# A change to a kernel

A Trainium2 kernel in raw Bass. Each change is traced through the code before it is run; then its result is given, and at the end why.

## The kernel

This version passes the check below. Parts that the changes do not touch are left out, as marked.

~~~python
from contextlib import ExitStack
import concourse.bass as bass
from concourse import mybir
ALU = mybir.AluOpType
ACT = mybir.ActivationFunctionType
AX = mybir.AxisListType
F32 = mybir.dt.float32
BF16 = mybir.dt.bfloat16
C, IMG, P, S, D = 3, 224, 16, 8, 192
G = (IMG - P) // S + 1
BG = IMG // S
TXT = 77
NH, HD = 12, 16
NEXP, SLOTS, HID = 8, 4, 24
NS = NEXP * SLOTS
N = G * G + 1 + TXT
NT = 7
GR = 4
TG = GR * G
TGL = G * G - (NT - 1) * TG
TX = 7
TS = TG + TX
TL = N - (NT - 1) * TS
NP = N + 1
HF = NP // 2
KB = 6
KR = KB * HD
KS = KR + 2
NG = NH // 4
UNITS = NG * NT
TILES = UNITS * 4
Q_PARTS = (0, 0, 1, 1, 0, 2)
K_PARTS = (0, 1, 0, 1, 2, 0)
LN_EPS, L2_EPS = 1e-5, 1e-6
LIMIT = 36.0
ERF_NUM = (0.00022905065861350646, 0.0034082910107109506, 0.050955695062380861, 0.18520832239976145,
           1.128379143519084)
ERF_DEN = (-1.1791602954361697e-7, 0.000023547966471313185, 0.0010179625278914885, 0.014070470171167667,
           0.11098505178285362, 0.49746925110067538, 1.0)
ERF_MAX = 3.7439211627767994
PER = dict(
    x_loaded=48, txt_loaded=32, a_filled=21, a_drained=21, a_chain=2, bound_chain=3, flag_ready=1, flag_seen=3, ln1_pool=2, xn_ready=1,
    hi_ready=8, r_ready=8, mid_ready=4, parts_ready=4, parts_written_0=32, parts_written_1=32,
    group_loaded_0=192, group_loaded_1=192, group_loaded_2=192, m_loaded=384, shift_written=16,
    shift_loaded_0=16, shift_loaded_1=16, shift_loaded_2=16, s_filled=84, exp_done=84, pv_done=21, o_bcast=3, o_guess=6, o_chain=6, o_ready=3,
    m_filled=86, m_drained=84, m_chain=2, shift_ready=1,
    c_filled=21, c_drained=21, c_chain=25, ln2_pool=8, x2_ready=1, disp_exp=1, comb_exp=1, diag_ready=1,
    hidden_ready=1, out_written=80,
)
def early_fusion(nc, B, t, scr_parts, scr_shift, out):
    with ExitStack() as ctx:
        def sb(name, shape, dt=F32):
            return ctx.enter_context(nc.sbuf_tensor(name, shape, dt))
        sem = {name: ctx.enter_context(nc.semaphore(name)) for name in PER}
        params_loaded = ctx.enter_context(nc.semaphore("params_loaded"))
        cls_placed = ctx.enter_context(nc.semaphore("cls_placed"))
        setup_dve = ctx.enter_context(nc.semaphore("setup_dve"))
        setup_pool = ctx.enter_context(nc.semaphore("setup_pool"))
        setup_done = ctx.enter_context(nc.semaphore("setup_done"))
# ... lines 60 to 82 left out
        xn = sb("xn", [TL, NT, D])
        xnT = sb("xnT", [97, 2, NP])
        st = sb("st", [TL, NT, 6])
        mv = sb("mv", [TL, NT, 2])
        ve = sb("ve", [TL, 8])
        rstd = sb("rstd", [TL, 8])
# ... lines 89 to 102 left out
        probs = sb("probs", [TL, 2, 4, NP])
        den = sb("den", [128, NP])
        rec = sb("rec", [128, NP])
        oT = sb("oT", [128, NG, NP])
        h2 = sb("h2", [TL, NT, D])
        x2 = sb("x2", [TL, NT, D])
        x2T = sb("x2T", [96, 2, NP])
        st2 = sb("st2", [TL, NT, 6])
        mv2 = sb("mv2", [TL, NT, 2])
# ... lines 112 to 135 left out
        ps_s = ctx.enter_context(nc.psum_tensor("ps_s", [128, 2, 2, 512], F32))
        ps_o = ctx.enter_context(nc.psum_tensor("ps_o", [128, 2, 512], F32))
        ps_a = ctx.enter_context(nc.psum_tensor("ps_a", [128, 512], F32))
        ps_c = ctx.enter_context(nc.psum_tensor("ps_c", [128, 512], F32))
        def upto(name, image, count):
            value = image * PER[name] + count
            return max(value, 0) if isinstance(value, int) else value
        def rows(tile):
            return TL if tile == NT - 1 else TS
        a_slot = [0, 1, 2, 3] + [5, 6, 7, 8] + list(range(9, 17)) + [17, 17, 18, 19, 20]
        a_at = {slot: [k for k, at in enumerate(a_slot) if at == slot] for slot in range(UNITS)}
        v_fill = {16: 0, 18: 1, 19: 2, 20: 3}
        c_slot = [0, 1, 2, 3] + [5, 6, 7, 8] + [9, 10, 10, 12, 12, 13, 14, 15, 16] + [17, 18, 19, 20]
        c_at = {slot: [k for k, at in enumerate(c_slot) if at == slot] for slot in range(UNITS)}
        pairs = [(0, 1), (2, 3), (4, 5), (6,)]
        quads = [(half, ts) for half in range(2) for ts in ((0, 1, 2, 3), (4, 5, 6))]
        block = ctx.enter_context(nc.Block())
        @block.sync
        def _(sp):
            load = lambda dst, src: sp.dma_start(dst, src).then_inc(params_loaded, 16)
            load(w_conv[:], t["w_conv"])
            load(w_qk[:], t["w_qk"])
# ... lines 158 to 172 left out
            def load_x(a):
                sp.wait_ge(sem["a_filled"], upto("a_filled", a - 1, 4))
                src = t["x"][bass.ds(a, 1)].rearrange("a s p n -> p (a s) n")
                sp.dma_start(xa[:], src[0:128]).then_inc(sem["x_loaded"], 16)
                sp.dma_start(xb[0:64], src[128:192, 0]).then_inc(sem["x_loaded"], 16)
                sp.dma_start(xb[64:128], src[128:192, 1]).then_inc(sem["x_loaded"], 16)
            def load_txt(a, half):
                if not isinstance(a, int) or a >= 2:
                    sp.wait_ge(sem["c_drained"], upto("c_drained", a - 2, 4))
                src = t["txt"][bass.ds(a, 1)].rearrange("a n d -> (a n) d")
                sp.dma_start(h[TG:TS, half, 0:NT - 1, :],
                             src[0:TX * (NT - 1)].rearrange("(t r) d -> r t d", r=TX)).then_inc(sem["txt_loaded"], 16)
                sp.dma_start(h[TGL + 1:TL, half, NT - 1, :], src[TX * (NT - 1):]).then_inc(sem["txt_loaded"], 16)
            def write_parts(a):
                for c in range(4):
# ... lines 188 to 198 left out
            def load_shift(g, half):
                sp.dma_start(Qs[KR:KS, half], scr_shift[:, 4 * g:4 * g + 4])\
                    .then_inc(sem[f"shift_loaded_{g}"], 16)
            def load_for_maxima(a, half):
                for g in (1, 2):
                    if g == 1:
                        sp.wait_ge(sem["s_filled"], upto("s_filled", a, 0))
                    else:
                        sp.wait_ge(sem["m_filled"], upto("m_filled", a, 56))
# ... lines 208 to 213 left out
            def store(c):
                dst = out[bass.ds(c, 1)].rearrange("a n d -> (a n) d")
                sp.wait_ge(sem["c_drained"], upto("c_drained", c, 21))
                put = lambda d, s: sp.dma_start(d, s).then_inc(sem["out_written"], 16)
                put(dst[1:1 + TG * (NT - 1)].rearrange("(t p) d -> p t d", p=TG), y[0:TG, 0:NT - 1])
                put(dst[1 + TG * (NT - 1):1 + G * G], y[0:TGL, NT - 1])
# ... lines 220 to 224 left out
            for half in range(2):
                sp.dma_start(h[TGL:TGL + 1, half, NT - 1, :], cls[0:1, 0, :]).then_inc(cls_placed, 16)
            def step(i, prep, att, fin, parity, ahead=True):
                if att:
                    sp.wait_ge(sem["s_filled"], upto("s_filled", i, 0))
                    sp.wait_ge(sem["m_filled"], upto("m_filled", i, 84))
                    sp.wait_ge(sem["shift_written"], upto("shift_written", i, 16))
                    load_group(1, 1 - parity, "group_loaded_1")
                    load_shift(1, 1 - parity)
                if prep:
                    load_txt(i + 1, 1 - parity)
                    if ahead:
                        load_x(i + 2)
                if att:
                    sp.wait_ge(sem["s_filled"], upto("s_filled", i, 28))
                    load_group(2, parity, "group_loaded_2")
                    load_shift(2, parity)
                if prep:
                    write_parts(i + 1)
                    sp.wait_ge(sem["s_filled"], upto("s_filled", i, 56))
                    for c in range(2):
                        sp.wait_ge(sem[f"parts_written_{c}"], upto(f"parts_written_{c}", i + 1, 32))
                    load_group(0, 1 - parity, "group_loaded_0")
                if prep:
                    sp.wait_ge(sem["flag_ready"], upto("flag_ready", i + 1, 1))
                    sp.sem_inc(sem["flag_seen"], 1)
                    with sp.If(sp.value_load(flag[0:1, 1 - parity:2 - parity]) > 0):
                        load_for_maxima(i + 1, parity)
                        send_shift(i + 1, 1 - parity)
                    with sp.Else():
                        sp.sem_inc(sem["m_loaded"], PER["m_loaded"])
                        sp.dma_start(scr_shift, t["no_shift"]).then_inc(sem["shift_written"], 16)
                        sp.dma_start(Qs[KR:KS, 1 - parity], t["no_shift"][:, 0:4]).then_inc(sem["shift_loaded_0"], 16)
                if fin:
                    store(i - 1)
# ... lines 260 to 268 left out
            sp.wait_ge(sem["out_written"], PER["out_written"] * B)
        @block.tensor
        def _(pe):
            mm = nc.tensor.matmul
            def prepare(a, k, half):
                bank = ps_a
                pe.wait_ge(sem["a_drained"], upto("a_drained", a, k))
                if k < 4:
                    if k == 0:
                        pe.wait_ge(sem["x_loaded"], upto("x_loaded", a, 48))
                    for n, tile in enumerate(pairs[k]):
                        g = 3 if tile == NT - 1 else GR
                        r0 = GR * tile
                        o = bank[0:g * G, n * D:n * D + D]
                        for q, (dr, dc) in enumerate(((0, 0), (0, 1), (1, 0), (1, 1))):
                            last = mm(o, xa[:, dc, G * (r0 + dr):G * (r0 + dr + g)], w_conv[:, q],
                                      start=(q == 0), stop=False, skip_group_check=True)
                        for dr in range(2):
                            last = mm(o, xb[:, G * (r0 + dr):G * (r0 + dr + g)], w_conv[:, 4 + dr],
                                      start=False, stop=(dr == 1), skip_group_check=True)
                    last.then_inc(sem["a_filled"], 1)
                elif k < 8:
                    if k == 4:
                        pe.wait_ge(sem["xn_ready"], upto("xn_ready", a, 1))
                    hf, tiles = quads[k - 4]
                    for n, tile in enumerate(tiles):
                        last = nc.tensor.transpose(bank[0:96, n * TS:n * TS + rows(tile)],
                                                   xn[0:rows(tile), tile, 96 * hf:96 * hf + 96],
                                                   ident[0:rows(tile), 0:rows(tile)])
                    last.then_inc(sem["a_filled"], 1)
                elif k < 16:
                    c, hf = divmod(k - 8, 2)
                    for kk in range(2):
                        last = mm(bank[0:96, 0:HF], w_qk[:, kk, 96 * c:96 * c + 96], xnT[0:96, kk, hf * HF:hf * HF + HF],
                                  start=(kk == 0), stop=(kk == 1))
                    last.then_inc(sem["a_filled"], 1)
                elif k == 17:
                    pe.wait_ge(sem["bound_chain"], upto("bound_chain", a, 3))
                    for c in range(2):
                        last = mm(bank[0:1, 6 * c:6 * c + 6], bound[:, c:c + 1], head_rows[:], start=True, stop=True,
                                  skip_group_check=True)
                    last.then_inc(sem["a_filled"], 1)
                else:
                    for n, tile in enumerate(pairs[v_fill[k]]):
                        for kk in range(2):
                            kp = 96 + kk
                            last = mm(bank[0:TL, n * D:n * D + D], xnT[0:kp, kk, TS * tile:TS * tile + TL],
                                      w_v[0:kp, kk], start=(kk == 0), stop=(kk == 1), skip_group_check=True)
                    last.then_inc(sem["a_filled"], 1)
            def finish(c, k):
                bank = ps_c
                pe.wait_ge(sem["c_drained"], upto("c_drained", c, k))
                if k < 4:
                    if k == 0:
                        pe.wait_ge(sem["o_ready"], upto("o_ready", c, 3))
                    for n, tile in enumerate(pairs[k]):
                        for g in range(NG):
                            last = mm(bank[0:TL, n * D:n * D + D], oT[:, g, TS * tile:TS * tile + TL], w_p[:, g],
                                      start=(g == 0), stop=(g == NG - 1), skip_group_check=True)
                elif k < 8:
                    if k == 4:
                        pe.wait_ge(sem["x2_ready"], upto("x2_ready", c, 1))
                    hf, tiles = quads[k - 4]
                    for n, tile in enumerate(tiles):
                        last = nc.tensor.transpose(bank[0:96, n * TS:n * TS + rows(tile)],
                                                   x2[0:rows(tile), tile, 96 * hf:96 * hf + 96],
                                                   ident[0:rows(tile), 0:rows(tile)])
                elif k < 10:
                    hf = k - 8
                    for kk in range(2):
                        last = mm(bank[0:NS, 0:HF], slots[:, kk], x2T[:, kk, hf * HF:hf * HF + HF],
                                  start=(kk == 0), stop=(kk == 1))
                elif k == 10:
                    for tile in range(NT):
                        for kk in range(2):
                            last = mm(bank[0:TL, tile * NS:tile * NS + NS], x2T[:, kk, TS * tile:TS * tile + TL],
                                      slots[:, kk], start=(kk == 0), stop=(kk == 1), skip_group_check=True)
                elif k == 11:
                    pe.wait_ge(sem["diag_ready"], upto("diag_ready", c, 1))
                    for tile in range(NT):
                        last = mm(bank[0:TL, tile * NS:tile * NS + NS], lT[:, TS * tile:TS * tile + TL], diag[:],
                                  start=True, stop=True, skip_group_check=True)
                elif k < 14:
                    pe.wait_ge(sem["comb_exp"], upto("comb_exp", c, 1))
                    for n, tile in enumerate(quads[k - 12][1]):
                        last = nc.tensor.transpose(bank[0:NS, n * TS:n * TS + rows(tile)], lc[0:rows(tile), tile],
                                                   ident[0:rows(tile), 0:rows(tile)])
                elif k == 14:
                    for hf in range(2):
                        for tile in range(NT):
                            m = rows(tile)
                            last = mm(bank[0:96, hf * NS:hf * NS + NS], x2[0:m, tile, 96 * hf:96 * hf + 96],
                                      disp[0:m, tile], start=(tile == 0), stop=(tile == NT - 1), skip_group_check=True)
                elif k == 15:
                    for m in range(2):
                        for kk in range(2):
                            last = mm(bank[0:96, m * NS:m * NS + NS], w_down[:, kk, 96 * m:96 * m + 96], xt[:, kk],
                                      start=(kk == 0), stop=(kk == 1), skip_group_check=True)
                elif k == 16:
                    pe.wait_ge(sem["hidden_ready"], upto("hidden_ready", c, 1))
                    for m in range(2):
                        last = mm(bank[0:NS, 0:D], hm[:, m], w_up[:, m], start=(m == 0), stop=(m == 1))
                else:
                    for n, tile in enumerate(pairs[k - 17]):
                        last = mm(bank[0:TL, n * D:n * D + D], cT[:, TS * tile:TS * tile + TL], yt[:],
                                  start=True, stop=True, skip_group_check=True)
                last.then_inc(sem["c_filled"], 1)
            def scores(b, unit, heads, half):
                g, tile = divmod(unit, NT)
                for j in heads:
                    n = 4 * unit + j
                    pe.wait_ge(sem["exp_done"], upto("exp_done", b, n - 1))
                    if tile == 0 and j == 0:
                        pe.wait_ge(sem[f"group_loaded_{g}"], upto(f"group_loaded_{g}", b, 192))
                        pe.wait_ge(sem[f"shift_loaded_{g}"], upto(f"shift_loaded_{g}", b, 16))
                    for hf in range(2):
                        last = mm(ps_s[0:rows(tile), n % 2, hf, 0:HF], Ks[:, (half + g) % 2, j, TS * tile:TS * tile + rows(tile)],
                                  Qs[:, (half + g) % 2, j, hf * HF:hf * HF + HF], start=True, stop=True)
                    last.then_inc(sem["s_filled"], 1)
            def weigh(b, unit, half):
                g, tile = divmod(unit, NT)
                m = rows(tile)
                pe.wait_ge(sem["exp_done"], upto("exp_done", b, 4 * unit + 4))
                if unit == 0:
                    pe.wait_ge(sem["a_drained"], upto("a_drained", b, 21))
                if tile == 0:
                    pe.wait_ge(sem["o_ready"], upto("o_ready", b, g))
                for hf in range(2):
                    for j in range(4):
                        last = mm(ps_o[32 * j:32 * j + HD + 1, hf, 0:HF], v[0:m, half, tile, 4 * g + j],
                                  probs[0:m, (half + unit) % 2, j, hf * HF:hf * HF + HF],
                                  start=(tile == 0), stop=(tile == NT - 1), tile_position=(0, 32 * j))
                last.then_inc(sem["pv_done"], 1)
            def maxima(a, half):
                pe.wait_ge(sem["group_loaded_0"], upto("group_loaded_0", a, 192))
                for head in range(NH):
                    g, j = divmod(head, 4)
                    if j == 0 and g:
                        pe.wait_ge(sem["m_loaded"], upto("m_loaded", a, 192 * g))
                    at = half if g == 0 else 1 - half
                    for tile in range(NT):
                        n = head * NT + tile
                        if n >= 2:
                            pe.wait_ge(sem["m_drained"], upto("m_drained", a, n - 1))
                        else:
                            pe.wait_ge(sem["exp_done"], upto("exp_done", a - 1, 84))
                        for hf in range(2):
                            lo = hf * (HF - 1)
# ... lines 417 to 419 left out
                for n, tiles in enumerate(((0, 1, 2, 3), (4, 5, 6))):
                    pe.wait_ge(sem["m_drained"], upto("m_drained", a, 84))
                    for q, tile in enumerate(tiles):
                        last = nc.tensor.transpose(ps_s[0:NH, 0, n, q * TS:q * TS + rows(tile)],
                                                   mx[0:rows(tile), tile], ident[0:rows(tile), 0:rows(tile)])
                    last.then_inc(sem["m_filled"], 1)
            def step(i, prep, att, fin, parity):
                if att:
                    scores(i, 0, range(4), parity)
                for s in range(UNITS):
                    if att and s + 1 < UNITS:
                        scores(i, s + 1, (0, 1), parity)
                    if fin and c_at[s]:
                        finish(i - 1, c_at[s][0])
                    if att and s + 1 < UNITS:
                        scores(i, s + 1, (2, 3), parity)
                    if prep:
                        for k in a_at[s]:
                            prepare(i + 1, k, 1 - parity)
                    if att:
                        weigh(i, s, parity)
                    if fin and len(c_at[s]) > 1:
                        finish(i - 1, c_at[s][1])
                if prep:
                    pe.wait_ge(sem["flag_ready"], upto("flag_ready", i + 1, 1))
                    pe.sem_inc(sem["flag_seen"], 1)
                    with pe.If(pe.value_load(flag[0:1, 1 - parity:2 - parity]) > 0):
                        maxima(i + 1, 1 - parity)
                    with pe.Else():
                        pe.sem_inc(sem["m_filled"], PER["m_filled"])
            pe.wait_ge(setup_done, 1)
            step(-1, True, False, False, 1)
            step(0, True, True, False, 0)
# ... lines 453 to 458 left out
        def _(act):
            def exps(b, unit, half):
                g, tile = divmod(unit, NT)
                m = rows(tile)
                for j in range(4):
                    n = 4 * unit + j
                    act.wait_ge(sem["s_filled"], upto("s_filled", b, n + 1))
                    if j == 0:
                        act.wait_ge(sem["pv_done"], upto("pv_done", b, unit - 1))
                    nc.scalar.activation(probs[0:m, (half + unit) % 2, j].rearrange("p (a n) -> p a n", a=2),
                                         ps_s[0:m, n % 2, :, 0:HF], ACT.Exp).then_inc(sem["exp_done"], 1)
            def guess(b, g):
                act.wait_ge(sem["o_bcast"], upto("o_bcast", b, g + 1))
                nc.scalar.activation(rec[:], den[:], ACT.Ln).then_inc(sem["o_guess"], 1)
                act.wait_ge(sem["o_guess"], upto("o_guess", b, 2 * g + 1))
                nc.scalar.activation(rec[:], rec[:], ACT.Exp, scale=-1.0).then_inc(sem["o_guess"], 1)
            def copy_qk(a, k):
                c, hf = divmod(k - 8, 2)
                act.wait_ge(sem["a_filled"], upto("a_filled", a, k + 1))
                if hf == 0:
                    act.wait_ge(sem["r_ready"], upto("r_ready", a, 2 * (c - 1)))
                nc.scalar.activation(f[:, c % 2, hf * HF:hf * HF + HF], ps_a[0:96, 0:HF], ACT.Identity,
                                     bias=b_qk[:, c:c + 1], scale=HD ** -0.5 if c < 2 else 1.0)\
                    .then_inc(sem["a_drained"], 1)
            def step(i, prep, att, fin, parity):
                if att:
                    exps(i, 0, parity)
                for s in range(UNITS):
                    if att and s + 1 < UNITS:
                        exps(i, s + 1, parity)
                    if prep and 9 <= s < 17:
                        copy_qk(i + 1, a_at[s][0])
                    if fin and s == 10:
                        act.wait_ge(sem["c_chain"], upto("c_chain", i - 1, 3))
                        nc.scalar.activation(lT[:, 0:N], lT[:, 0:N], ACT.Exp, bias=nmax[:], accum_out=dsum[:])\
                            .then_inc(sem["disp_exp"], 1)
                        act.wait_ge(sem["c_drained"], upto("c_drained", i - 1, 11))
                        nc.scalar.activation(lc[:], lc[:], ACT.Exp).then_inc(sem["comb_exp"], 1)
                    if att and s % NT == NT - 1:
                        guess(i, s // NT)
            act.preload_act_table_set("natural_log_exp_and_others")
            act.wait_ge(setup_done, 1)
            step(-1, True, False, False, 1)
            step(0, True, True, False, 0)
            with act.Fori(0, (B - 2) // 2) as j:
                step(2 * j + 1, True, True, True, 1)
# ... lines 505 to 508 left out
        def _(dve):
            V = nc.vector
# ... lines 511 to 542 left out
            def prepare(a, k, half):
                if not 8 <= k < 16:
                    dve.wait_ge(sem["a_filled"], upto("a_filled", a, k + 1))
                if k < 4:
                    n, t0 = len(pairs[k]), pairs[k][0]
                    m = TG if n == 2 else TGL
                    dve.wait_ge(sem["c_drained"], upto("c_drained", a - 2, k + 1))
                    V.tensor_tensor(h[0:m, half, t0:t0 + n], ps_a[0:m, 0:n * D].rearrange("p (t d) -> p t d", d=D),
                                    pos[0:m, t0:t0 + n], ALU.add).then_inc(sem["a_drained"], 1)
                elif k < 8:
                    hf, tiles = quads[k - 4]
                    c0 = TS * tiles[0]
                    c1 = TS * tiles[-1] + rows(tiles[-1])
                    V.tensor_copy(xnT[0:96, hf, c0:c1], ps_a[0:96, 0:c1 - c0]).then_inc(sem["a_drained"], 1)
                elif k < 16:
                    c, hf = divmod(k - 8, 2)
                    cols = slice(hf * HF, hf * HF + HF)
                    dve.wait_ge(sem["a_drained"], upto("a_drained", a, k + 1))
                    dve.wait_ge(sem[f"parts_written_{c % 2}"], upto(f"parts_written_{c % 2}", a, 16 * (c // 2)))
                    V.tensor_copy(parts[:, c % 2, 0, cols], f[:, c % 2, cols]).then_inc(sem["hi_ready"], 1)
                    V.tensor_reduce(top[:, c, hf:hf + 1], f[:, c % 2, cols], axis=AX.X, op=ALU.max,
                                    apply_absolute_value=True)
                    dve.wait_ge(sem["hi_ready"], upto("hi_ready", a, k - 7))
                    V.tensor_tensor(r[:, c % 2, cols], f[:, c % 2, cols], parts[:, c % 2, 0, cols], ALU.subtract)\
                        .then_inc(sem["r_ready"], 1)
                elif k == 17:
                    V.tensor_reduce(most[:], ps_a[0:1, 0:12], axis=AX.X, op=ALU.max).then_inc(sem["a_drained"], 1)
                    dve.wait_ge(sem["a_drained"], upto("a_drained", a, 18))
                    dve.wait_ge(sem["flag_seen"], upto("flag_seen", a - 1, 0))
                    V.tensor_scalar(flag[0:1, half:half + 1], most[:], LIMIT, None, ALU.is_gt)\
                        .then_inc(sem["flag_ready"], 1)
                else:
                    n, t0 = len(pairs[v_fill[k]]), pairs[v_fill[k]][0]
                    V.tensor_copy(v[:, half, t0:t0 + n, :, 0:HD],
                                  ps_a[0:TL, 0:n * D].rearrange("p (t g d) -> p t g d", g=NH, d=HD))\
                        .then_inc(sem["a_drained"], 1)
            def bounds(a):
                V.memset(held[:, 3:4], 0.0).then_inc(sem["bound_chain"], 1)
                dve.wait_ge(sem["bound_chain"], upto("bound_chain", a, 1))
                V.tensor_tensor(top[:, :, 0], top[:, :, 0], top[:, :, 1], ALU.max).then_inc(sem["bound_chain"], 1)
                dve.wait_ge(sem["bound_chain"], upto("bound_chain", a, 2))
                V.tensor_tensor(bound[:], top[:, 0:2, 0], top[:, 2:4, 0], ALU.mult).then_inc(sem["bound_chain"], 1)
            def carry(n):
                V.memset(held[:, n:n + 1], 0.0)
            def stats(src, into, agg, chain, image):
                for tile in range(NT):
                    last = V.bn_stats(into[:, tile], src[:, tile])
                last.then_inc(sem[chain], 1)
                dve.wait_ge(sem[chain], upto(chain, image, 1))
                carry(0)
                for tile in range(NT):
                    last = V.bn_aggr(agg[:, tile], into[:, tile])
                last.then_inc(sem[chain], 1)
            def normalise(dst, src, agg, factor, ready):
                for tile in range(NT):
                    last = V.tensor_scalar(dst[:, tile], src[:, tile], agg[:, tile, 0:1], factor[:, tile:tile + 1],
                                           ALU.subtract, ALU.mult)
                last.then_inc(sem[ready], 1)
            def maxima(a):
                for n in range(TILES):
                    head, tile = divmod(n, NT)
                    dve.wait_ge(sem["m_filled"], upto("m_filled", a, n + 1))
                    V.tensor_reduce(mx[:, tile, head:head + 1], ps_s[0:TL, n % 2, :, 0:HF], axis=AX.XY, op=ALU.max)\
                        .then_inc(sem["m_drained"], 1)
                dve.wait_ge(sem["shift_written"], upto("shift_written", a, 0))
                dve.wait_ge(sem["m_filled"], upto("m_filled", a, 86))
                V.tensor_scalar(neg[:, 0:4 * TS], ps_s[0:NH, 0, 0, 0:4 * TS], -1.0, None, ALU.mult)
                V.tensor_scalar(neg[:, 4 * TS:N], ps_s[0:NH, 0, 1, 0:N - 4 * TS], -1.0, None, ALU.mult)\
                    .then_inc(sem["m_chain"], 1)
                dve.wait_ge(sem["m_chain"], upto("m_chain", a, 1))
                V.tensor_copy(shift[:, 0], neg[:]).then_inc(sem["m_chain"], 1)
                dve.wait_ge(sem["m_chain"], upto("m_chain", a, 2))
                V.tensor_tensor(shift[:, 1], neg[:], shift[:, 0], ALU.subtract).then_inc(sem["shift_ready"], 1)
            def divide(b, g):
                dve.wait_ge(sem["pv_done"], upto("pv_done", b, NT * (g + 1)))
                dve.wait_ge(sem["c_filled"], upto("c_filled", b - 1, 4))
                dve.wait_ge(sem["o_ready"], upto("o_ready", b, g))
                carry(2)
                V.stream_shuffle(den[:].rearrange("p (a n) -> p a n", a=2), ps_o[:, :, 0:HF], [HD] * 32)\
                    .then_inc(sem["o_bcast"], 1)
                dve.wait_ge(sem["o_guess"], upto("o_guess", b, 2 * g + 2))
                V.tensor_tensor(den[:], den[:], rec[:], ALU.mult).then_inc(sem["o_chain"], 1)
                dve.wait_ge(sem["o_chain"], upto("o_chain", b, 2 * g + 1))
                V.scalar_tensor_tensor(den[:], den[:], 2.0, rec[:], ALU.subtract, ALU.mult)\
                    .then_inc(sem["o_chain"], 1)
                dve.wait_ge(sem["o_chain"], upto("o_chain", b, 2 * g + 2))
                V.scalar_tensor_tensor(oT[:, g].rearrange("p (a n) -> p a n", a=2), ps_o[:, :, 0:HF], -1.0,
                                       den[:].rearrange("p (a n) -> p a n", a=2), ALU.mult, ALU.mult)\
                    .then_inc(sem["o_ready"], 1)
            step_count = [0]
            def chain(ins, c):
                step_count[0] += 1
                ins.then_inc(sem["c_chain"], 1)
                dve.wait_ge(sem["c_chain"], upto("c_chain", c, step_count[0]))
            def finish(c, k, half):
                dve.wait_ge(sem["c_filled"], upto("c_filled", c, k + 1))
                drained = lambda ins: ins.then_inc(sem["c_drained"], 1)
                if k < 4:
                    n, t0 = len(pairs[k]), pairs[k][0]
                    drained(V.tensor_tensor(h2[:, t0:t0 + n], ps_c[0:TL, 0:n * D].rearrange("p (t d) -> p t d", d=D),
                                            h[:, half, t0:t0 + n], ALU.add))
                elif k < 8:
                    hf, tiles = quads[k - 4]
                    c0 = TS * tiles[0]
                    c1 = TS * tiles[-1] + rows(tiles[-1])
                    drained(V.tensor_copy(x2T[:, hf, c0:c1], ps_c[0:96, 0:c1 - c0]))
                elif k < 10:
                    c0, c1 = (0, HF) if k == 8 else (HF, N)
                    drained(V.tensor_copy(lT[:, c0:c1], ps_c[0:NS, 0:c1 - c0]))
                    if k == 9:
                        dve.wait_ge(sem["c_drained"], upto("c_drained", c, 10))
                        chain(V.tensor_reduce(nmax[:], lT[:, 0:N], axis=AX.X, op=ALU.max, negate=True), c)
                elif k == 10:
                    logits = ps_c[0:TL, 0:NT * NS].rearrange("p (t s) -> p t s", s=NS)
                    chain(V.tensor_reduce(cmax[:], logits, axis=AX.X, op=ALU.max), c)
                    drained(V.tensor_tensor(lc[:], logits, cmax[:].unsqueeze(2).to_broadcast([TL, NT, NS]),
                                            ALU.subtract))
                elif k == 11:
                    drained(V.tensor_copy(disp[:].rearrange("p t s -> p (t s)"), ps_c[0:TL, 0:NT * NS]))
                elif k < 14:
                    tiles = quads[k - 12][1]
                    c0 = TS * tiles[0]
                    c1 = TS * tiles[-1] + rows(tiles[-1])
                    drained(V.tensor_copy(cT[:, c0:c1], ps_c[0:NS, 0:c1 - c0]))
                elif k == 14:
                    drained(V.tensor_copy(xt[:].rearrange("p a s -> p (a s)"), ps_c[0:96, 0:2 * NS]))
                elif k == 15:
                    drained(V.tensor_tensor(u[:], ps_c[0:96, 0:2 * NS].rearrange("p (a s) -> p a s", s=NS),
                                            b_down[:].unsqueeze(2).to_broadcast([96, 2, NS]), ALU.add))
                    dve.wait_ge(sem["c_drained"], upto("c_drained", c, 16))
                    gelu(c)
                elif k == 16:
                    drained(V.tensor_tensor(yt[:], ps_c[0:NS, 0:D], b_up[:], ALU.add))
                else:
                    if k == 17:
                        dve.wait_ge(sem["out_written"], upto("out_written", c, 0))
                    for n, tile in enumerate(pairs[k - 17]):
                        last = V.scalar_tensor_tensor(y[:, tile], ps_c[0:TL, n * D:n * D + D], crec[:, tile:tile + 1],
                                                      h2[:, tile], ALU.mult, ALU.add)
                    drained(last)
            def weights(c):
                dve.wait_ge(sem["disp_exp"], upto("disp_exp", c, 1))
                chain(V.reciprocal(drec[:], dsum[:]), c)
                V.tensor_scalar(diag[:], ident[0:NS, 0:NS], drec[:], None, ALU.mult).then_inc(sem["diag_ready"], 1)
                dve.wait_ge(sem["comb_exp"], upto("comb_exp", c, 1))
                chain(V.tensor_reduce(csum[:], lc[:], axis=AX.X, op=ALU.add), c)
                chain(V.reciprocal(crec[:], csum[:]), c)
            def gelu(c):
# ... lines 691 to 702 left out
                chain(V.tensor_tensor(pn[:], pn[:], pd[:], ALU.mult), c)
                chain(V.scalar_tensor_tensor(pn[:], pn[:], 1.0, u[:], ALU.add, ALU.mult), c)
                V.scalar_tensor_tensor(hm[:], pn[:], 0.5, mask[:], ALU.mult, ALU.mult).then_inc(sem["hidden_ready"], 1)
            def step(i, prep, att, fin, parity):
                step_count[0] = 0
                for s in range(UNITS):
                    if fin:
                        if s == 4:
                            dve.wait_ge(sem["ln2_pool"], upto("ln2_pool", i - 1, 8))
                            normalise(x2, h2, mv2, sc2, "x2_ready")
                        if s == 11:
                            weights(i - 1)
                        for k in c_at[s][:1]:
                            finish(i - 1, k, 1 - parity)
                        if s == 3:
                            dve.wait_ge(sem["c_drained"], upto("c_drained", i - 1, 4))
                            for tile in range(NT):
                                last = V.bn_stats(st2[:, tile], h2[:, tile])
                            chain(last, i - 1)
                            carry(1)
                            for tile in range(NT):
                                last = V.bn_aggr(mv2[:, tile], st2[:, tile])
                            chain(last, i - 1)
                    if prep:
                        if s == 4:
                            dve.wait_ge(sem["ln1_pool"], upto("ln1_pool", i + 1, 2))
                            normalise(xn, h[:, 1 - parity], mv, rstd, "xn_ready")
                        for k in a_at[s]:
                            prepare(i + 1, k, 1 - parity)
                        if s == 16:
                            bounds(i + 1)
                        if s == 3:
                            dve.wait_ge(sem["a_drained"], upto("a_drained", i + 1, 4))
                            dve.wait_ge(sem["txt_loaded"], upto("txt_loaded", i + 1, 32))
                            stats(h[:, 1 - parity], st, mv, "a_chain", i + 1)
                    if att and s % NT == NT - 1:
                        divide(i, s // NT)
                    if fin:
                        for k in c_at[s][1:]:
                            finish(i - 1, k, 1 - parity)
                if fin:
                    assert step_count[0] == PER["c_chain"], step_count
                if prep:
                    dve.wait_ge(sem["flag_ready"], upto("flag_ready", i + 1, 1))
                    dve.sem_inc(sem["flag_seen"], 1)
                    with dve.If(dve.value_load(flag[0:1, 1 - parity:2 - parity]) > 0):
                        maxima(i + 1)
                    with dve.Else():
                        dve.sem_inc(sem["m_drained"], PER["m_drained"])
                        dve.sem_inc(sem["m_chain"], PER["m_chain"])
                        dve.sem_inc(sem["shift_ready"], PER["shift_ready"])
# ... lines 754 to 761 left out
        def _(pool):
            G_ = nc.gpsimd
            pool.wait_ge(setup_dve, 3)
            G_.tensor_tensor(nrm[:].rearrange("p a s -> p (a s)"), nrm[:].rearrange("p a s -> p (a s)"),
                             const[0:96, 1, 0:2 * SLOTS], ALU.pow).then_inc(setup_pool, 1)
            def layernorm1(a):
                pool.wait_ge(sem["a_chain"], upto("a_chain", a, 2))
                G_.tensor_tensor(ve[:, 0:NT], mv[:, :, 1], const[0:TL, 3, 0:NT], ALU.add).then_inc(sem["ln1_pool"], 1)
                pool.wait_ge(sem["ln1_pool"], upto("ln1_pool", a, 1))
                G_.tensor_tensor(rstd[:, 0:NT], ve[:, 0:NT], const[0:TL, 0, 0:NT], ALU.pow).then_inc(sem["ln1_pool"], 1)
            def layernorm2(c):
                ops = [
# ... lines 774 to 776 left out
                    lambda: G_.tensor_tensor(nr2[:, 0:NT], nr2[:, 0:NT], const[0:TL, 1, 0:NT], ALU.pow),
                    lambda: G_.tensor_tensor(nr2[:, 0:NT], nr2[:, 0:NT], rstd2[:, 0:NT], ALU.mult),
                    lambda: G_.tensor_tensor(nr2[:, 0:NT], nr2[:, 0:NT], const[0:TL, 4, 0:NT], ALU.add),
                    lambda: G_.tensor_tensor(nr2[:, 0:NT], nr2[:, 0:NT], const[0:TL, 2, 0:NT], ALU.pow),
                    lambda: G_.tensor_tensor(sc2[:, 0:NT], rstd2[:, 0:NT], nr2[:, 0:NT], ALU.mult),
                ]
                pool.wait_ge(sem["c_chain"], upto("c_chain", c, 2))
                for n, op in enumerate(ops):
                    pool.wait_ge(sem["ln2_pool"], upto("ln2_pool", c, n))
                    op().then_inc(sem["ln2_pool"], 1)
            def split(a, c):
                pool.wait_ge(sem["r_ready"], upto("r_ready", a, 2 * c + 2))
                G_.tensor_tensor(parts[:, c % 2, 1], r[:, c % 2], const[0:96, 6, 0:1].to_broadcast([96, NP]), ALU.add).then_inc(sem["mid_ready"], 1)
                pool.wait_ge(sem["mid_ready"], upto("mid_ready", a, c + 1))
                G_.tensor_tensor(parts[:, c % 2, 2], r[:, c % 2], parts[:, c % 2, 1], ALU.subtract)\
                    .then_inc(sem["parts_ready"], 1)
            def step(i, prep, att, fin, parity):
                if fin:
                    layernorm2(i - 1)
                if prep:
                    layernorm1(i + 1)
                    for c in range(4):
                        split(i + 1, c)
            step(-1, True, False, False, 1)
            step(0, True, True, False, 0)
            with pool.Fori(0, (B - 2) // 2) as j:
                step(2 * j + 1, True, True, True, 1)
# ... lines 804 to 806 left out
def kernel(**inputs):
# ... lines 808 to 812 left out
    B = inp["x"].shape[0]
# ... lines 814 to 851 left out
    t = {k[3:]: nc.dram_tensor(k, v.shape, mybir.dt.from_np(v.dtype), kind="ExternalInput").ap()
         for k, v in arrays.items()}
    scr_parts = nc.dram_tensor("scr_parts", [4, 96, 3, NP], BF16, kind="Internal").ap()
    scr_shift = nc.dram_tensor("scr_shift", [2, NH, NP], BF16, kind="Internal").ap()
    out = nc.dram_tensor("out", [B, N, D], F32, kind="ExternalOutput").ap()
# ... lines 857 to 860 left out
~~~

## The check

Each version is built for the chip and then run in the instruction-level simulator with its race detector on. The run must end, and the outputs must be finite and agree with the reference within bounds. A version can fail by a data race, a semaphore race, a deadlock, NaN or inf, wrong values, a read of memory that it has not written, or a refusal by the build. The simulator fills memory that was never written with NaN and refuses most reads of bytes that still belong to an earlier tile.

## Change 1, to the kernel above

~~~diff
--- before.py
+++ after.py
@@ -42,7 +42,7 @@
     x_loaded=48, txt_loaded=32, a_filled=21, a_drained=21, a_chain=2, bound_chain=3, flag_ready=1, flag_seen=3, ln1_pool=2, xn_ready=1,
     hi_ready=8, r_ready=8, mid_ready=4, parts_ready=4, parts_written_0=32, parts_written_1=32,
     group_loaded_0=192, group_loaded_1=192, group_loaded_2=192, m_loaded=384, shift_written=16,
-    shift_loaded_0=16, shift_loaded_1=16, shift_loaded_2=16, s_filled=84, exp_done=84, pv_done=21, o_bcast=3, o_guess=6, o_chain=6, o_ready=3,
+    shift_loaded_0=16, shift_loaded_1=16, shift_loaded_2=16, s_filled=84, exp_done=84, pv_done=21, o_copied=3, o_bcast=3, o_guess=6, o_chain=6, o_ready=3,
     m_filled=86, m_drained=84, m_chain=2, shift_ready=1,
     c_filled=21, c_drained=21, c_chain=25, ln2_pool=8, x2_ready=1, disp_exp=1, comb_exp=1, diag_ready=1,
     hidden_ready=1, out_written=80,
@@ -145,7 +145,7 @@
         a_slot = [0, 1, 2, 3] + [5, 6, 7, 8] + list(range(9, 17)) + [17, 17, 18, 19, 20]
         a_at = {slot: [k for k, at in enumerate(a_slot) if at == slot] for slot in range(UNITS)}
         v_fill = {16: 0, 18: 1, 19: 2, 20: 3}
-        c_slot = [0, 1, 2, 3] + [5, 6, 7, 8] + [9, 10, 10, 12, 12, 13, 14, 15, 16] + [17, 18, 19, 20]
+        c_slot = [1, 2, 3, 4] + [6, 7, 8, 9] + [10, 11, 11, 13, 13, 14, 15, 16, 17] + [18, 19, 20, 20]
         c_at = {slot: [k for k, at in enumerate(c_slot) if at == slot] for slot in range(UNITS)}
         pairs = [(0, 1), (2, 3), (4, 5), (6,)]
         quads = [(half, ts) for half in range(2) for ts in ((0, 1, 2, 3), (4, 5, 6))]
@@ -385,20 +385,21 @@
                         last = mm(ps_s[0:rows(tile), n % 2, hf, 0:HF], Ks[:, (half + g) % 2, j, TS * tile:TS * tile + rows(tile)],
                                   Qs[:, (half + g) % 2, j, hf * HF:hf * HF + HF], start=True, stop=True)
                     last.then_inc(sem["s_filled"], 1)
-            def weigh(b, unit, half):
+            def weigh(b, unit, half, hf):
                 g, tile = divmod(unit, NT)
                 m = rows(tile)
-                pe.wait_ge(sem["exp_done"], upto("exp_done", b, 4 * unit + 4))
-                if unit == 0:
-                    pe.wait_ge(sem["a_drained"], upto("a_drained", b, 21))
-                if tile == 0:
-                    pe.wait_ge(sem["o_ready"], upto("o_ready", b, g))
-                for hf in range(2):
-                    for j in range(4):
-                        last = mm(ps_o[32 * j:32 * j + HD + 1, hf, 0:HF], v[0:m, half, tile, 4 * g + j],
-                                  probs[0:m, (half + unit) % 2, j, hf * HF:hf * HF + HF],
-                                  start=(tile == 0), stop=(tile == NT - 1), tile_position=(0, 32 * j))
-                last.then_inc(sem["pv_done"], 1)
+                if hf == 0:
+                    pe.wait_ge(sem["exp_done"], upto("exp_done", b, 4 * unit + 4))
+                    if unit == 0:
+                        pe.wait_ge(sem["a_drained"], upto("a_drained", b, 21))
+                    if tile == 0:
+                        pe.wait_ge(sem["o_bcast"], upto("o_bcast", b, g))
+                for j in range(4):
+                    last = mm(ps_o[32 * j:32 * j + HD + 1, hf, 0:HF], v[0:m, half, tile, 4 * g + j],
+                              probs[0:m, (half + unit) % 2, j, hf * HF:hf * HF + HF],
+                              start=(tile == 0), stop=(tile == NT - 1), tile_position=(0, 32 * j))
+                if hf == 1:
+                    last.then_inc(sem["pv_done"], 1)
             def maxima(a, half):
                 pe.wait_ge(sem["group_loaded_0"], upto("group_loaded_0", a, 192))
                 for head in range(NH):
@@ -427,17 +428,24 @@
                 if att:
                     scores(i, 0, range(4), parity)
                 for s in range(UNITS):
-                    if att and s + 1 < UNITS:
-                        scores(i, s + 1, (0, 1), parity)
+                    more = att and s + 1 < UNITS
+                    if more:
+                        scores(i, s + 1, (0,), parity)
                     if fin and c_at[s]:
                         finish(i - 1, c_at[s][0])
-                    if att and s + 1 < UNITS:
-                        scores(i, s + 1, (2, 3), parity)
+                    if more:
+                        scores(i, s + 1, (1,), parity)
+                    if att:
+                        weigh(i, s, parity, 0)
+                    if more:
+                        scores(i, s + 1, (2,), parity)
+                    if att:
+                        weigh(i, s, parity, 1)
+                    if more:
+                        scores(i, s + 1, (3,), parity)
                     if prep:
                         for k in a_at[s]:
                             prepare(i + 1, k, 1 - parity)
-                    if att:
-                        weigh(i, s, parity)
                     if fin and len(c_at[s]) > 1:
                         finish(i - 1, c_at[s][1])
                 if prep:
@@ -483,19 +491,21 @@
             def step(i, prep, att, fin, parity):
                 if att:
                     exps(i, 0, parity)
+                if fin:
+                    guess(i - 1, NG - 1)
                 for s in range(UNITS):
                     if att and s + 1 < UNITS:
                         exps(i, s + 1, parity)
+                    if att and s % NT == 0 and s:
+                        guess(i, s // NT - 1)
                     if prep and 9 <= s < 17:
                         copy_qk(i + 1, a_at[s][0])
-                    if fin and s == 10:
+                    if fin and s == 11:
                         act.wait_ge(sem["c_chain"], upto("c_chain", i - 1, 3))
                         nc.scalar.activation(lT[:, 0:N], lT[:, 0:N], ACT.Exp, bias=nmax[:], accum_out=dsum[:])\
                             .then_inc(sem["disp_exp"], 1)
                         act.wait_ge(sem["c_drained"], upto("c_drained", i - 1, 11))
                         nc.scalar.activation(lc[:], lc[:], ACT.Exp).then_inc(sem["comb_exp"], 1)
-                    if att and s % NT == NT - 1:
-                        guess(i, s // NT)
             act.preload_act_table_set("natural_log_exp_and_others")
             act.wait_ge(setup_done, 1)
             step(-1, True, False, False, 1)
@@ -613,21 +623,23 @@
                 V.tensor_copy(shift[:, 0], neg[:]).then_inc(sem["m_chain"], 1)
                 dve.wait_ge(sem["m_chain"], upto("m_chain", a, 2))
                 V.tensor_tensor(shift[:, 1], neg[:], shift[:, 0], ALU.subtract).then_inc(sem["shift_ready"], 1)
-            def divide(b, g):
+            def collect(b, g):
                 dve.wait_ge(sem["pv_done"], upto("pv_done", b, NT * (g + 1)))
                 dve.wait_ge(sem["c_filled"], upto("c_filled", b - 1, 4))
+                V.tensor_copy(oT[:, g].rearrange("p (a n) -> p a n", a=2), ps_o[:, :, 0:HF])\
+                    .then_inc(sem["o_copied"], 1)
                 dve.wait_ge(sem["o_ready"], upto("o_ready", b, g))
                 carry(2)
                 V.stream_shuffle(den[:].rearrange("p (a n) -> p a n", a=2), ps_o[:, :, 0:HF], [HD] * 32)\
                     .then_inc(sem["o_bcast"], 1)
+            def divide(b, g):
                 dve.wait_ge(sem["o_guess"], upto("o_guess", b, 2 * g + 2))
                 V.tensor_tensor(den[:], den[:], rec[:], ALU.mult).then_inc(sem["o_chain"], 1)
                 dve.wait_ge(sem["o_chain"], upto("o_chain", b, 2 * g + 1))
                 V.scalar_tensor_tensor(den[:], den[:], 2.0, rec[:], ALU.subtract, ALU.mult)\
                     .then_inc(sem["o_chain"], 1)
                 dve.wait_ge(sem["o_chain"], upto("o_chain", b, 2 * g + 2))
-                V.scalar_tensor_tensor(oT[:, g].rearrange("p (a n) -> p a n", a=2), ps_o[:, :, 0:HF], -1.0,
-                                       den[:].rearrange("p (a n) -> p a n", a=2), ALU.mult, ALU.mult)\
+                V.scalar_tensor_tensor(oT[:, g], oT[:, g], -1.0, den[:], ALU.mult, ALU.mult)\
                     .then_inc(sem["o_ready"], 1)
             step_count = [0]
             def chain(ins, c):
@@ -707,14 +719,16 @@
                 step_count[0] = 0
                 for s in range(UNITS):
                     if fin:
-                        if s == 4:
+                        if s == 0:
+                            divide(i - 1, NG - 1)
+                        if s == 5:
                             dve.wait_ge(sem["ln2_pool"], upto("ln2_pool", i - 1, 8))
                             normalise(x2, h2, mv2, sc2, "x2_ready")
-                        if s == 11:
+                        if s == 12:
                             weights(i - 1)
                         for k in c_at[s][:1]:
                             finish(i - 1, k, 1 - parity)
-                        if s == 3:
+                        if s == 4:
                             dve.wait_ge(sem["c_drained"], upto("c_drained", i - 1, 4))
                             for tile in range(NT):
                                 last = V.bn_stats(st2[:, tile], h2[:, tile])
@@ -735,8 +749,10 @@
                             dve.wait_ge(sem["a_drained"], upto("a_drained", i + 1, 4))
                             dve.wait_ge(sem["txt_loaded"], upto("txt_loaded", i + 1, 32))
                             stats(h[:, 1 - parity], st, mv, "a_chain", i + 1)
+                    if att and s % NT == 1 and s > 1:
+                        divide(i, s // NT - 1)
                     if att and s % NT == NT - 1:
-                        divide(i, s // NT)
+                        collect(i, s // NT)
                     if fin:
                         for k in c_at[s][1:]:
                             finish(i - 1, k, 1 - parity)
~~~

### Trace

1. Hunks in order.
- PER: adds the semaphore `o_copied=3`.
- `c_slot`: fills of `ps_c` move: k=0..3 to slots 1..4, k=4..7 to 6..9, k=8..16 to 10,11,11,13,13,14,15,16,17, k=17..20 to 18,19,20,20. `a_slot` stays as context.
- `weigh`: split by `hf`; `ps_o`; the wait on `o_ready` becomes one on `o_bcast`; `pv_done` rises only after hf 1.
- PE `step`: new interleaving of `scores`, `finish` and `weigh`.
- ACT `step`: `guess` moves to s=7, s=14 and the head of the next step; softmax exps move to s=11. Touches `rec`, `den`, `lT`, `lc`.
- DVE `divide`: split into `collect` (copies `ps_o` to `oT`, shuffles into `den`) and `divide` (in place on `oT`).
- DVE `step`: last divide at s=0 of the next step, LN2 at s=4 and 5, `weights` at 12, `divide` at s=8 and 15, `collect` at 6, 13, 20.

2. Sizes: G=27, TG=108, TS=115, N=807, NP=808, HF=404, TL=117. `c_slot` has 4+4+9+4=21 entries, matching `c_filled=21`. `c_at[11]=[9,10]`, `c_at[13]=[11,12]`, `c_at[20]=[19,20]`, `c_at[0]=[]`. No slot holds more than two, so `c_at[s][0]` and `c_at[s][1]` on PE cover all fills.

3. Can PE overwrite `ps_o` while DVE still reads it? `weigh` at unit 7 waits `upto("o_bcast", b, 1)`. That increment is on `stream_shuffle`, issued after `tensor_copy`. The Trainium skill's PSUM page states that the VectorE queue is strict FIFO, and the DVE page says the pipeline flush keeps the next op from starting early, so the copy's read precedes the shuffle's completion. At unit 0 of image b the wait is 3b, the third shuffle of image b-1. Both `ps_o` banks are read only after `pv_done` reaches 7(g+1), which follows the hf 1 matmuls. This is closed by the `o_bcast` wait.

4. Does `oT` change under `finish`? `collect` keeps `dve.wait_ge(sem["c_filled"], upto("c_filled", b - 1, 4))` ahead of the copy, so the four fills that read the old `oT` are complete. The read of `oT` in `divide` comes after the `o_guess` and `o_chain` waits. `o_guess` follows `o_bcast`, which follows the copy. The formula still gives -o·(d·r-2)·r, and both `oT` and `den` default to F32. `o_copied` has no waiter, which harms nothing.

5. `den` and `rec`: the shuffle for g waits `o_ready` ≥ 3b+g, so the previous divide has finished with both. `divide` for g=0 and 1 sits at s=8 and 15, before the collects at 13 and 20. g=2 is divided at s=0 of the next step, before the collect at s=6. Closed by the `o_ready` wait in `collect`.

6. PE against ACT: `scores(s+1, 1)` waits `exp_done` 4s+4, the same value as `weigh(s)`. `scores(s+1, 2)` waits 4s+5, an exp that needs `pv_done` ≥ s, already given by `weigh(s-1)` in the previous slot. `probs` reuse is guarded by that same `pv_done` wait. No cycle here.

7. ACT at s=7: `exps(i,8)` comes first, then `guess(i,0)` waits `o_bcast` 3i+1, set by the DVE at slot 6. At s=11 the `c_chain` 3 wait is met by `finish` k=9 on DVE at slot 11, and `c_drained` 11 by k=10 in the same slot. `weights` at 12 follows, and k=11 at 13 finds `diag_ready`. These agree.

8. The shift of `c_slot` against the unshifted `a_slot` is the next question: does anything in `prepare` depend on `finish`? DVE `prepare` for k<4 has `dve.wait_ge(sem["c_drained"], upto("c_drained", a - 2, k + 1))`. It guards `h[..., half, ...]`, whose half holds image a-2 until `finish` has added it into `h2`.

9. First trips. Step -1: a=0, the value is -42+1, clamped to 0. Step 0: a=1, -21+1, clamped to 0. Both pass, and neither has `fin`.

10. Step 1, the first body of `Fori`, has `prep`, `att` and `fin`; i=1, a=2. DVE at s=0 runs `divide(0, 2)`: its `o_guess` wait of 6 is met by ACT `guess(0, 2)` after `exps(1, 0)`. Then `c_at[0][:1]` is empty, so no `finish` is issued. Then `a_at[0]=[0]` gives `prepare(2, 0)`, which waits `a_filled` 43 and then `c_drained` ≥ 0·21+1 = 1.

11. Who increments `c_drained` to 1? Only `drained(...)` in DVE `finish(0, 0)`, now at slot 1 of this same DVE stream, behind the waiting instruction. The before version had k=0 at slot 0, and `finish` stands ahead of `prepare` inside a slot, so the wait was met. Does another engine increment `c_drained`? SP, PE and ACT only wait on it in the printed lines, and the pool's printed lines do not touch it. Step 0 has fin=False, so the counter is still 0 on entry.

12. The same self-wait recurs: `prepare` k=1 at slot 1 wants `finish` k=1 at slot 2, and so on to k=3 at slot 3 against slot 4. With DVE stopped at slot 0, PE halts at latest on `a_drained` or `c_drained` for its next fills, and ACT halts behind it.

13. Is the loop body reached? `Fori(0, (B - 2) // 2)` runs once B is at least 4. B comes from `inp["x"].shape[0]` and the drawn shape is not printed. With B=2 the loop's range would be empty. A kernel with this loop as its steady state makes B ≥ 4 very likely.

14. Remaining places. The last image's third group depends on a closing step with `fin`, whose call lines are left out. The full-partition read of `ps_o` by `tensor_copy` covers the partitions and columns that the shuffle also reads; the initialisation lines are left out. `step_count` stays at 25, since `chain` calls are only moved.

15. Weighing: the `ps_o`, `oT`, `den` and `rec` hand-offs close. The self-wait on `c_drained` at slot 0 of step 1 holds on every schedule, because both sides are in one engine's program order. The forecast is a hang in the first loop iteration; the residue of doubt is the unseen value of B.

Verdict before the run: it deadlocks (chance of passing: 3 in 100).

### Result

The version deadlocked.

~~~text
DeadlockException: Deadlock detected!
simulate(): machine quiescent with 41 timeline(s) still parked — deadlock:
  core 0 I-12614: parked on SemWait { wait: SyncWait { sync_type: semaphore, id: 137, ant_name: Some("c_drained"), wait_mode: sem_ge_reg, wait_value: None, wait_reg: Some("DVE_tmp_12611") }, receive_overhead_ns: 7 }
  core 0 I-17411: parked on SemWait { wait: SyncWait { sync_type: semaphore, id: 137, ant_name: Some("c_drained"), wait_mode: sem_ge_reg, wait_value: None, wait_reg: Some("SP_tmp_295") }, receive_overhead_ns: 0 }
  core 0 I-17997: parked on SemWait { wait: SyncWait { sync_type: semaphore, id: 124, ant_name: Some("s_filled"), wait_mode: sem_ge_reg, wait_value: None, wait_reg: Some("Activation_tmp_9423") }, receive_overhead_ns: 4 }
  core 0 I-18648: parked on SemWait { wait: SyncWait { sync_type: semaphore, id: 138, ant_name: Some("c_chain"), wait_mode: sem_ge_reg, wait_value: None, wait_reg: Some("Pool_tmp_17003") }, receive_overhead_ns: 8 }
  core 0 I-2674: parked on SemWait { wait: SyncWait { sync_type: semaphore, id: 103, ant_name: Some("a_drained"), wait_mode: sem_ge_reg, wait_value: None, wait_reg: Some("PE_tmp_2671") }, receive_overhead_ns: 29 }
[cut]
~~~

## Trying a fix

Steps 11 and 12 found it: DVE I-12614 is parked on `c_drained`; the register-valued wait puts it inside `Fori`. SP's parked `c_drained` wait shows the slip's second edge, through `txt_loaded` to `stats`. Repair: preparation must follow the moved `c_slot`; restoring `c_slot` would undo the change.

~~~diff
--- before.py
+++ after.py
@@ -143,5 +143,5 @@
         def rows(tile):
             return TL if tile == NT - 1 else TS
-        a_slot = [0, 1, 2, 3] + [5, 6, 7, 8] + list(range(9, 17)) + [17, 17, 18, 19, 20]
+        a_slot = [1, 2, 3, 4] + [5, 6, 7, 8] + list(range(9, 17)) + [17, 17, 18, 19, 20]
         a_at = {slot: [k for k, at in enumerate(a_slot) if at == slot] for slot in range(UNITS)}
         v_fill = {16: 0, 18: 1, 19: 2, 20: 3}
@@ -739,5 +739,5 @@
                             chain(last, i - 1)
                     if prep:
-                        if s == 4:
+                        if s == 5:
                             dve.wait_ge(sem["ln1_pool"], upto("ln1_pool", i + 1, 2))
                             normalise(xn, h[:, 1 - parity], mv, rstd, "xn_ready")
@@ -746,5 +746,5 @@
                         if s == 16:
                             bounds(i + 1)
-                        if s == 3:
+                        if s == 4:
                             dve.wait_ge(sem["a_drained"], upto("a_drained", i + 1, 4))
                             dve.wait_ge(sem["txt_loaded"], upto("txt_loaded", i + 1, 32))
~~~

Each `finish` k below 4 now precedes `prepare` k in the same slot. At slot 4 the fourth drain frees `load_txt` before `stats` waits on `txt_loaded`; `normalise` at slot 5 still precedes the transposes. PE reaches `prepare` k=4 only after its slot-5 scores, and the counts stay at 21. The risk is a race in the new `ps_o`, `oT` or `den` hand-offs, which the hang hid, or in left-out lines; the printed waits seem to close them. Chance of passing: 85 in 100.

The patched version passed the check.

The run confirms the cure: each text load and fill 0 to 3 again gets its `c_drained` count before the DVE stream waits on the result. It ran in the simulator, not on a chip, and tested the three hunks only together. In program order those fills now stand a slot later, and `normalise` loses its one-slot lead over the transposes. The moves of `c_slot`, `collect` and `divide` stay. That restoring `c_slot` "would undo the change" says too much: it would take back only the shift of the slots, and the splits of `divide` and `weigh` would stay.

## Why change 1 failed

The rule comes from the code: one DVE stream executes its waits in program order, and only DVE `finish` increments `c_drained` in the printed lines. In the kernel before the change, fills 0 to 3 of both lists shared their slots, with `finish` ahead of `prepare`.

A chip would hang too: the Trainium skill's page Debugging Trainium Hangs lists unsatisfiable semaphore waits as a cause (not run).

The trace in hindsight. Steps 10 and 11 decided it and hold. Steps 8 and 12 stopped at `prepare`: `load_txt` also waits on `c_drained`, so `stats` at slot 3 would have blocked as well.

False: step 3, "the pipeline flush keeps the next op from starting early". The Vector engine page says that a next op that is not held starts earlier. The queue's FIFO order is the remaining support; the `ps_o` hand-off is not what failed.

The deadlock inside the loop settles step 13: B is at least 4. Until then that rested on a guess about the unprinted shape. Step 14 rested on left-out lines for the closing step and the initialisation of `ps_o`; the patched version's pass bears both out in the simulator.

To carry over. When a software-pipelined schedule shifts one stage's slots, check every wait that another stage in the same engine's stream makes on the shifted stage's counter, directly or through another engine, starting with the first step in which both stages run.
